# A change to a kernel

A Trainium2 kernel in raw Bass. Each change is traced through the code before it is run; then its result is given, and at the end why.

## The inputs

From the reference program:

~~~python
kernel_name = 'mk_conv_preact_d1_conv_nchw1024_r2_cbe761'
_drawn_inputs = setup_inputs
def setup_inputs(seed: int=0):
    np.random.seed(seed)
    _w = jnp.asarray
    def _rec_inputs():
        import jax
        import jax.numpy as jnp
        _gk = jax.random.key(seed)
        x = -8.268e-05 + 0.9999 * jax.random.normal(jax.random.fold_in(_gk, 1), (32, 512, 28, 28), jnp.float32)
        return x
    x = _rec_inputs()
    def _L0_conv_setup():
        import jax, jax.numpy as jnp
        import numpy as np
        GROUPS = 4
        WEIGHT_LEVELS = 16
        ACT_LEVELS = 16
        BN_EPS = 1e-05
        def ste_round(v):
            return v + jax.lax.stop_gradient(jnp.round(v) - v)
        key = jax.random.key(seed)
        k_x, k_w = jax.random.split(key)
        B, C, H, W = (32, 512, 28, 28)
        Cg = C // GROUPS
        x = jax.random.normal(k_x, (B, C, H, W), dtype=jnp.float32)
        weight = jax.random.normal(k_w, (C, Cg), dtype=jnp.float32) * 0.05
        return {'x': x, 'weight': weight, 'lW': jnp.float32(-0.15), 'uW': jnp.float32(0.15), 'lA': jnp.float32(-2.0), 'uA': jnp.float32(2.0), 'gamma': jnp.ones((C,), jnp.float32), 'beta': jnp.zeros((C,), jnp.float32), 'running_mean': jnp.zeros((C,), jnp.float32), 'running_var': jnp.ones((C,), jnp.float32)}
    _L0_conv_all = _L0_conv_setup()
    _L0_conv_in = {k: v for k, v in _L0_conv_all.items() if k in ('weight', 'lW', 'uW', 'lA', 'uA', 'gamma', 'beta', 'running_mean', 'running_var')}
    del _L0_conv_all
    return {'x': x, 'L0_conv_weight': _L0_conv_in['weight'], 'L0_conv_lW': _L0_conv_in['lW'], 'L0_conv_uW': _L0_conv_in['uW'], 'L0_conv_lA': _L0_conv_in['lA'], 'L0_conv_uA': _L0_conv_in['uA'], 'L0_conv_gamma': _L0_conv_in['gamma'], 'L0_conv_beta': _L0_conv_in['beta'], 'L0_conv_running_mean': _L0_conv_in['running_mean'], 'L0_conv_running_var': _L0_conv_in['running_var']}
def setup_inputs(seed=0):
    import zlib
    import numpy as np
    out = dict(_drawn_inputs(seed))
    spreads = {'L0_conv_gamma': (1.0, 0.2),
     'L0_conv_beta': (0.0, 0.28),
     'L0_conv_running_mean': (0.0, 0.271),
     'L0_conv_running_var': (1.0, 0.2)}
    factors = {}
    for name, (base, spread) in spreads.items():
        noise = np.random.default_rng([zlib.crc32(name.encode()), seed]).standard_normal(out[name].shape)
        drawn = base * np.exp(spread * noise) if base else spread * noise
        out[name] = jnp.asarray(drawn.astype(out[name].dtype))
    for name, factor in factors.items():
        out[name] = (out[name] * factor).astype(out[name].dtype)
    return out
~~~

## The kernel

This version passes the check below.

~~~python
from contextlib import ExitStack
import concourse.bass as bass
from concourse import mybir
ALU = mybir.AluOpType
ACT = mybir.ActivationFunctionType
AXIS = mybir.AxisListType
F32 = mybir.dt.float32
BF16 = mybir.dt.bfloat16
I16 = mybir.dt.int16
P = 128
CONV_GROUPS = 4
NORM_GROUPS = 32
NORM_EPS = 1e-5
BN_EPS = 1e-5
LEVELS = 16
TOP = float(LEVELS - 1)
RING = 12
PARTS = 3
AHEAD = 5
SINGLE = 2
HELPED = 4
ACT_STORES = 30
SETS = 3
SUBSETS = 4
DMA = 16
def fused_norm_quantised_conv(nc, x, weight, limits, channel_params, out):
    B, C, H, W = x.shape
    G = CONV_GROUPS
    HW = H * W
    HALF = HW // 2
    PER_NORM = C // NORM_GROUPS
    COUNT = HW // SUBSETS
    PAIRS = B // 2
    assert C == G * P and B % 2 == 0 and HALF <= nc.vector.BN_STATS_FMAX and HALF % 2 == 0
    x_v = x.rearrange("b (g p) h w -> b p g (h w)", p=P)
    out_v = out.rearrange("b (g p) h w -> b p g (h w)", p=P)
    def stats_on_dve(u):
        return 3 if u < 2 else 2
    def quant_on_act(n):
        return 2 if n == 0 else 3
    def affine_on_act(n):
        return 2 if n >= B - HELPED else 0
    def y_pool_until(n):
        return sum(G - affine_on_act(i) for i in range(n + 1))
    def y_act_until(n):
        return sum(affine_on_act(i) for i in range(n + 1))
    def q_act_until(n):
        return sum(quant_on_act(i) for i in range(n + 1))
    def q_pool_until(n):
        return sum(G - quant_on_act(i) for i in range(n + 1))
    def squares_until(u):
        return sum(2 * (G - stats_on_dve(i)) for i in range(u + 1))
    def squares_before(n):
        return sum(G - stats_on_dve(i // 2) for i in range(n))
    def halves_until(u):
        return sum(4 * stats_on_dve(i) for i in range(u + 1))
    def output_group(g):
        return (g + G - 1) % G
    with ExitStack() as ctx:
        def sb(name, shape, dtype):
            return ctx.enter_context(nc.sbuf_tensor(name, shape, dtype))
        def ps(name, shape, dtype):
            return ctx.enter_context(nc.psum_tensor(name, shape, dtype))
        def sem(name):
            return ctx.enter_context(nc.semaphore(name))
        images = sb("images", [P, RING, G, HW], F32)
        levels = sb("levels", [P, 2, G, HW], I16)
        codes = sb("codes", [P, 2, G, HW], BF16)
        stats = sb("stats", [P, 2, 2, G, SUBSETS, 3], F32)
        sums = sb("sums", [P, 2, 2, 2, G], F32)
        unused = sb("unused", [P, 2, HW], BF16)
        gmean = sb("gmean", [P, 2, 2, G], F32)
        dev = sb("dev", [P, 2, G, SUBSETS], F32)
        dev2 = sb("dev2", [P, 2, G, SUBSETS], F32)
        half_var = sb("half_var", [P, 2 * G], F32)
        std = sb("std", [P, 2, G], F32)
        rough = sb("rough", [P, 2, G], F32)
        newt = sb("newt", [P, 3, 2 * G], F32)
        three_halves = sb("three_halves", [P, 2 * G], F32)
        minus_half = sb("minus_half", [P, G], F32)
        norm = sb("norm", [P, 2, 2 * G], F32)
        scaled = sb("scaled", [P, 2, 2, 2 * G], F32)
        coef = sb("coef", [P, 2, 2, 2, 2 * G], F32)
        coef_mul = sb("coef_mul", [P, 2, 2], F32)
        coef_add = sb("coef_add", [P, 2, 2, 2 * G], F32)
        w_raw = sb("w_raw", [P, G, P], F32)
        w_lev = sb("w_lev", [P, G, P], I16)
        w_rest = sb("w_rest", [P, G, P], F32)
        w_t = sb("w_t", [P, PARTS, G, P], BF16)
        rows = sb("rows", [4 * G, P], F32)
        limit_row = sb("limit_row", [1, 4], F32)
        one_row = sb("one_row", [1, P], F32)
        cols = sb("cols", [P, 5, G], F32)
        bounds = cols[:, 4]
        w_rng = sb("w_rng", [P, 2], F32)
        a_rng = sb("a_rng", [P, 2], F32)
        bn = sb("bn", [P, 5, G], F32)
        floor = sb("floor", [P, G], F32)
        eps = sb("eps", [P, 2], F32)
        early = sb("early", [P, 1], F32)
        ident = sb("ident", [P, P], F32)
        avg = sb("avg", [P, P], F32)
        avg_one = sb("avg_one", [P, P], F32)
        avg_n = sb("avg_n", [P, P], F32)
        prod = ps("prod", [P, SETS, 2, 512], F32)
        mean_ps = ps("mean_ps", [P, 512], F32)
        var_ps = ps("var_ps", [P, 512], F32)
        prep_ps = prod[:, 0, 0].rearrange("p (g o) -> p g o", g=G)
        cols_ps = prod[:, 1, 0]
        first_loaded = [[sem(f"first_loaded{n}_{g}") for g in range(G)] for n in range(SINGLE)]
        x_loaded = [sem(f"x_loaded{j}") for j in range(RING)]
        stored = [sem(f"stored{j}") for j in range(RING)]
        rows_in = sem("rows_in")
        limits_in = sem("limits_in")
        weights_in = sem("weights_in")
        eps_done = sem("eps_done")
        consts_done = sem("consts_done")
        cols_turned = sem("cols_turned")
        cols_done = sem("cols_done")
        ranges_done = sem("ranges_done")
        floor_done = sem("floor_done")
        w_scaled = sem("w_scaled")
        w_turned = sem("w_turned")
        w_ready = sem("w_ready")
        prep_step = sem("prep_step")
        consts_step = sem("consts_step")
        bn_done = sem("bn_done")
        bn_summed = sem("bn_summed")
        summed = sem("summed")
        squared = sem("squared")
        mean_done = sem("mean_done")
        gmean_done = sem("gmean_done")
        dev_step = sem("dev_step")
        dev_done = sem("dev_done")
        var_done = sem("var_done")
        std_done = sem("std_done")
        rough_done = sem("rough_done")
        coef_step = sem("coef_step")
        coef_done = sem("coef_done")
        q_act = sem("q_act")
        q_pool = sem("q_pool")
        capped = sem("capped")
        multiplied = sem("multiplied")
        y_pool = sem("y_pool")
        y_act = sem("y_act")
        final = sem("final")
        block = ctx.enter_context(nc.Block())
        def wait_image(engine, n, g):
            if n < SINGLE:
                engine.wait_ge(first_loaded[n][g], DMA)
            else:
                engine.wait_ge(x_loaded[n % RING], DMA * (n // RING + (1 if n % RING >= SINGLE else 0)))
        @block.sync
        def _(sync):
            for n in range(SINGLE):
                for g in (0, G - 1, 1, 2):
                    sync.dma_start(images[:, n, g], x_v[n][:, g]).then_inc(first_loaded[n][g], DMA)
                if n == 0:
                    sync.dma_start(w_raw[:], weight.rearrange("(g o) i -> o g i", o=P)).then_inc(weights_in, DMA)
            def load(n):
                j = n % RING
                if n >= RING:
                    sync.wait_ge(stored[j], DMA * (n // RING))
                sync.dma_start(images[:, j], x_v[n]).then_inc(x_loaded[j], DMA)
            def store(n):
                sync.wait_ge(final, G * n + G)
                sync.dma_start(out_v[n], images[:, n % RING]).then_inc(stored[n % RING], DMA)
            for n in range(SINGLE, B):
                load(n)
            for n in range(ACT_STORES, B - 1):
                store(n)
            for g in range(G):
                o = output_group(g)
                sync.wait_ge(final, G * (B - 1) + g + 1)
                sync.dma_start(out_v[B - 1][:, o], images[:, (B - 1) % RING, o]).then_inc(stored[(B - 1) % RING], DMA)
            for j in range(RING):
                stores = len(range(j, B, RING)) + (G - 1 if j == (B - 1) % RING else 0)
                sync.wait_ge(stored[j], DMA * stores)
        @block.scalar
        def _(act):
            act.dma_start(rows[:], channel_params.rearrange("k (g p) -> (k g) p", p=P)).then_inc(rows_in, DMA)
            act.dma_start(limit_row[:], limits).then_inc(limits_in, DMA)
            act.wait_ge(eps_done, 1)
            nc.scalar.activation(early[:], eps[:, 0:1], ACT.Sqrt, bias=eps[:, 1:2])
            act.wait_ge(cols_turned, 1)
            nc.scalar.activation(cols[:], cols_ps[:, 0:5 * G], ACT.Identity).then_inc(cols_done, 1)
            def take_sum(n, g):
                u, j = n // 2, n % 2
                first = g == stats_on_dve(u)
                if first or n < SINGLE:
                    wait_image(act, n, g)
                if first and n:
                    act.wait_ge(squared, squares_before(n))
                if first and j == 0 and u >= 2:
                    act.wait_ge(dev_done, u - 1)
                    act.wait_ge(var_done, u - 1)
                nc.scalar.activation(unused[:, g % 2], images[:, n % RING, g], ACT.Identity, scale=1.0 / HW,
                                     accum_out=sums[:, u % 2, 0, j, g:g + 1]).then_inc(summed, 1)
            def take_squares(n, g):
                u, j = n // 2, n % 2
                act.wait_ge(summed, squares_before(n) + g - stats_on_dve(u) + 1)
                nc.scalar.activation(unused[:, g % 2], images[:, n % RING, g], ACT.Square, scale=-1.0,
                                     bias=sums[:, u % 2, 0, j, g:g + 1],
                                     accum_out=sums[:, u % 2, 1, j, g:g + 1]).then_inc(squared, 1)
            def copy_mean(u):
                act.wait_ge(mean_done, u + 1)
                if u >= 2:
                    act.wait_ge(coef_done, u - 1)
                nc.scalar.activation(gmean[:, u % 2], mean_ps[:, 0:2 * G], ACT.Identity).then_inc(gmean_done, 1)
            def deviation(u):
                act.wait_ge(var_done, u + 1)
                if u >= 1:
                    act.wait_ge(coef_done, u)
                nc.scalar.activation(half_var[:], var_ps[:, 0:2 * G], ACT.Identity, bias=eps[:, 1:2], scale=0.5)
                nc.scalar.activation(std[:], var_ps[:, 0:2 * G], ACT.Sqrt, bias=eps[:, 0:1]).then_inc(std_done, 1)
            def store(n):
                if 0 <= n < ACT_STORES:
                    act.wait_ge(final, G * n + G)
                    act.dma_start(out_v[n], images[:, n % RING]).then_inc(stored[n % RING], DMA)
            def quantise(n, g):
                u, j = n // 2, n % 2
                if g == 0 and j == 0:
                    act.wait_ge(coef_done, u + 1)
                if g == 0 and n >= 2:
                    act.wait_ge(capped, n - 1)
                nc.scalar.activation(levels[:, n % 2, g], images[:, n % RING, g], ACT.Relu,
                                     bias=coef[:, u % 2, 1, 0, G * j + g:G * j + g + 1],
                                     scale=coef[:, u % 2, 0, 0, G * j + g:G * j + g + 1]).then_inc(q_act, 1)
            def affine(n, g):
                u, j, o = n // 2, n % 2, output_group(g)
                act.wait_ge(q_act, q_act_until(n - 1) + o + 1)
                here = images[:, n % RING, o]
                nc.scalar.activation(here, here, ACT.Identity, bias=coef[:, u % 2, 1, 1, G * j + o:G * j + o + 1],
                                     scale=coef[:, u % 2, 0, 1, G * j + o:G * j + o + 1]).then_inc(y_act, 1)
            def image_sums(n):
                for g in range(stats_on_dve(n // 2), G):
                    take_sum(n, g)
            def image_squares(n):
                for g in range(stats_on_dve(n // 2), G):
                    take_squares(n, g)
            def image_stats(n):
                image_sums(n)
                image_squares(n)
            image_stats(0)
            image_stats(1)
            copy_mean(0)
            image_stats(2)
            deviation(0)
            image_stats(3)
            for g in range(quant_on_act(0)):
                quantise(0, g)
            for n in range(-1, B - 1):
                m = n + AHEAD
                if n % 2:
                    u = (n + 3) // 2
                    for g in range(quant_on_act(n + 2) if n + 2 < B else 0):
                        quantise(n + 2, g)
                        if g == 0 and u < PAIRS:
                            copy_mean(u)
                    store(n - 1)
                    if m < B:
                        image_sums(m)
                    if u < PAIRS:
                        deviation(u)
                    if m < B:
                        image_squares(m)
                    for g in range(G - affine_on_act(n + 1), G):
                        affine(n + 1, g)
                else:
                    for g in range(G - affine_on_act(n + 1), G):
                        affine(n + 1, g)
                    if m < B:
                        image_stats(m)
                    store(n - 1)
                    for g in range(quant_on_act(n + 2) if n + 2 < B else 0):
                        quantise(n + 2, g)
        @block.gpsimd
        def _(pool):
            step = [0]
            def chained(ins):
                step[0] += 1
                ins.then_inc(consts_step, 1)
                pool.wait_ge(consts_step, step[0])
            nc.gpsimd.memset(eps[:, 0:1], NORM_EPS)
            nc.gpsimd.memset(eps[:, 1:2], 0.5 * NORM_EPS).then_inc(eps_done, 1)
            nc.gpsimd.memset(three_halves[:], 1.5)
            nc.gpsimd.memset(one_row[:], 1.0)
            nc.gpsimd.memset(coef_add[:, 0, 0], 0.0)
            nc.gpsimd.memset(coef_add[:, 0, 1], 1.0)
            nc.gpsimd.memset(coef_mul[:, 0, 1:2], 1.0)
            nc.gpsimd.memset(coef_mul[:, 1, 1:2], -1.0)
            nc.gpsimd.memset(minus_half[:], -0.5)
            nc.gpsimd.memset(ident[:], 0.0)
            chained(nc.gpsimd.memset(avg_one[:], 1.0 / PER_NORM))
            nc.gpsimd.affine_select(out=ident[:], in_=ident[:], compare_op=ALU.not_equal, fill=1.0, base=0,
                                    pattern=[[-1, P]], channel_multiplier=1)
            blocks = avg_one[:].rearrange("p (b c) -> p b c", c=PER_NORM)
            chained(nc.gpsimd.affine_select(out=blocks, in_=blocks, compare_op=ALU.is_ge, fill=0.0, base=0,
                                            pattern=[[-PER_NORM, P // PER_NORM], [0, PER_NORM]], channel_multiplier=1))
            chained(nc.gpsimd.affine_select(out=blocks, in_=blocks, compare_op=ALU.is_ge, fill=0.0, base=PER_NORM - 1,
                                            pattern=[[PER_NORM, P // PER_NORM], [0, PER_NORM]], channel_multiplier=-1))
            nc.gpsimd.tensor_scalar(avg[:], avg_one[:], 1.0 / SUBSETS, None, ALU.mult)
            nc.gpsimd.tensor_scalar(avg_n[:], avg_one[:], 1.0 / HW, None, ALU.mult).then_inc(consts_done, 1)
            pool.wait_ge(cols_done, 1)
            chained(nc.gpsimd.tensor_scalar(bn[:, 0], cols[:, 3], BN_EPS, None, ALU.add))
            chained(nc.gpsimd.tensor_tensor(bn[:, 1], bn[:, 0], minus_half[:], ALU.pow))
            chained(nc.gpsimd.tensor_tensor(bn[:, 2], bn[:, 1], cols[:, 0], ALU.mult))
            nc.gpsimd.tensor_scalar(bn[:, 3], bn[:, 2], 1.0 / (TOP * TOP), None, ALU.mult)
            chained(nc.gpsimd.tensor_tensor(bn[:, 4], bn[:, 2], cols[:, 2], ALU.mult))
            nc.gpsimd.tensor_tensor(floor[:], bn[:, 4], cols[:, 1], ALU.subtract).then_inc(floor_done, 1)
            nc.gpsimd.tensor_tensor(coef_add[:, 1, 1].rearrange("p (j g) -> p j g", j=2),
                                    cols[:, 1].unsqueeze(1).to_broadcast([P, 2, G]),
                                    bn[:, 4].unsqueeze(1).to_broadcast([P, 2, G]), ALU.subtract)
            def deviations(u):
                k, par = stats_on_dve(u), u % 2
                pool.wait_ge(gmean_done, u + 1)
                if u >= 1:
                    pool.wait_ge(var_done, u)
                mean = gmean[:, par].unsqueeze(3)
                nc.gpsimd.tensor_tensor(dev[:, :, 0:k], stats[:, par, :, 0:k, :, 1],
                                        mean[:, :, 0:k].to_broadcast([P, 2, k, SUBSETS]), ALU.subtract)
                own = sums[:, par, 0].unsqueeze(3)
                nc.gpsimd.tensor_tensor(dev[:, :, k:G], own[:, :, k:G].to_broadcast([P, 2, G - k, SUBSETS]),
                                        mean[:, :, k:G].to_broadcast([P, 2, G - k, SUBSETS]),
                                        ALU.subtract).then_inc(dev_step, 1)
                pool.wait_ge(dev_step, u + 1)
                nc.gpsimd.tensor_tensor(dev2[:], dev[:], dev[:], ALU.mult).then_inc(dev_done, 1)
            LINKS = 6
            def linked(u, k, ins):
                ins.then_inc(coef_step, 1)
                pool.wait_ge(coef_step, LINKS * u + k)
            def coefficients(u):
                par = u % 2
                pool.wait_ge(rough_done, u + 1)
                if u >= 2:
                    pool.wait_ge(q_act, q_act_until(2 * u - 3))
                    if y_act_until(2 * u - 3):
                        pool.wait_ge(y_act, y_act_until(2 * u - 3))
                rough_ = rough[:].rearrange("p j g -> p (j g)")
                linked(u, 1, nc.gpsimd.tensor_tensor(newt[:, 0], rough_, rough_, ALU.mult))
                linked(u, 2, nc.gpsimd.tensor_tensor(newt[:, 1], newt[:, 0], half_var[:], ALU.mult))
                linked(u, 3, nc.gpsimd.tensor_tensor(newt[:, 2], three_halves[:], newt[:, 1], ALU.subtract))
                linked(u, 4, nc.gpsimd.tensor_tensor(norm[:, 0], newt[:, 2], rough_, ALU.mult))
                linked(u, 5, nc.gpsimd.tensor_tensor(norm[:, 1], gmean[:, par].rearrange("p j g -> p (j g)"), norm[:, 0],
                                                     ALU.mult))
                linked(u, 6, nc.gpsimd.tensor_tensor(scaled[:], norm[:].unsqueeze(2).to_broadcast([P, 2, 2, 2 * G]),
                                                     coef_mul[:].unsqueeze(3).to_broadcast([P, 2, 2, 2 * G]), ALU.mult))
                nc.gpsimd.tensor_tensor(coef[:, par], scaled[:], coef_add[:], ALU.add).then_inc(coef_done, 1)
            def affine(n, g):
                u, j, o = n // 2, n % 2, output_group(g)
                if o < quant_on_act(n):
                    pool.wait_ge(q_act, (q_act_until(n - 1) if n else 0) + o + 1)
                here = images[:, n % RING, o]
                nc.gpsimd.tensor_scalar(here, here, coef[:, u % 2, 0, 1, G * j + o:G * j + o + 1],
                                        coef[:, u % 2, 1, 1, G * j + o:G * j + o + 1], ALU.mult,
                                        ALU.add).then_inc(y_pool, 1)
            def quantise(n):
                u, j = n // 2, n % 2
                if j == 0:
                    pool.wait_ge(coef_done, u + 1)
                if n >= 2:
                    pool.wait_ge(capped, n - 1)
                for g in range(quant_on_act(n), G):
                    nc.gpsimd.tensor_scalar(levels[:, n % 2, g], images[:, n % RING, g],
                                            coef[:, u % 2, 0, 0, G * j + g:G * j + g + 1],
                                            coef[:, u % 2, 1, 0, G * j + g:G * j + g + 1], ALU.mult,
                                            ALU.add).then_inc(q_pool, 1)
            deviations(0)
            pool.wait_ge(ranges_done, 1)
            coefficients(0)
            quantise(0)
            for n in range(-1, B - 1):
                mine = G - affine_on_act(n + 1)
                if n % 2 == 0 and (n + 2) // 2 < PAIRS:
                    coefficients((n + 2) // 2)
                for g in range(mine):
                    affine(n + 1, g)
                    if n % 2 and g == 0 and (n + 3) // 2 < PAIRS:
                        deviations((n + 3) // 2)
                if n + 2 < B:
                    quantise(n + 2)
        @block.vector
        def _(dve):
            step = [0]
            def chained(ins):
                step[0] += 1
                ins.then_inc(prep_step, 1)
                dve.wait_ge(prep_step, step[0])
            def half_stats(n, g, h):
                u, j = n // 2, n % 2
                if h == 0 and (g == 0 or n < SINGLE):
                    wait_image(dve, n, g)
                if (j, g, h) == (0, 0, 0) and u >= 2:
                    dve.wait_ge(dev_done, u - 1)
                two = stats[:, u % 2, j, g, 2 * h:2 * h + 2].rearrange("p s k -> p (s k)")
                nc.vector.bn_stats(two, images[:, n % RING, g, h * HALF:(h + 1) * HALF]).then_inc(bn_done, 1)
            def sum_stats(u):
                k, par = stats_on_dve(u), u % 2
                dve.wait_ge(bn_done, halves_until(u))
                if u >= 2:
                    dve.wait_ge(var_done, u - 1)
                for what in range(2):
                    done = nc.vector.tensor_reduce(sums[:, par, what, :, 0:k], stats[:, par, :, 0:k, :, what + 1],
                                                   AXIS.X, ALU.add)
                done.then_inc(bn_summed, 1)
            def cap(n):
                dve.wait_ge(q_act, q_act_until(n))
                dve.wait_ge(q_pool, q_pool_until(n))
                nc.vector.tensor_scalar(codes[:, n % 2], levels[:, n % 2], 0.0, TOP, ALU.max, ALU.min).then_inc(capped, 1)
            def finish(n, g):
                o = output_group(g)
                k = G * n + g
                dve.wait_ge(multiplied, k + 1)
                two = images[:, n % RING, o].rearrange("p (h f) -> p h f", h=2)
                nc.vector.scalar_tensor_tensor(out=two, in0=prod[:, k % SETS, :, 0:HALF], scalar=floor[:, o:o + 1],
                                               in1=two, op0=ALU.max, op1=ALU.add).then_inc(final, 1)
            def image_stats(n):
                for g in range(stats_on_dve(n // 2)):
                    for h in range(2):
                        half_stats(n, g, h)
            def rough_rstd(u):
                dve.wait_ge(std_done, u + 1)
                nc.vector.reciprocal(rough[:], std[:]).then_inc(rough_done, 1)
            def group_stats(n, g):
                half_stats(n, g, 0)
                half_stats(n, g, 1)
            group_stats(0, 0)
            dve.wait_ge(cols_done, 1)
            nc.vector.tensor_tensor(w_rng[:, 0:1], bounds[:, 1:2], bounds[:, 0:1], ALU.subtract)
            chained(nc.vector.tensor_tensor(a_rng[:, 0:1], bounds[:, 3:4], bounds[:, 2:3], ALU.subtract))
            nc.vector.reciprocal(w_rng[:, 1:2], w_rng[:, 0:1])
            chained(nc.vector.reciprocal(a_rng[:, 1:2], a_rng[:, 0:1]))
            nc.vector.tensor_scalar(coef_mul[:, 0, 0:1], a_rng[:, 1:2], TOP, None, ALU.mult)
            nc.vector.tensor_scalar(coef_mul[:, 1, 0:1], a_rng[:, 1:2], -TOP, None, ALU.mult)
            nc.vector.tensor_scalar(coef_add[:, 1, 0], a_rng[:, 1:2].to_broadcast([P, 2 * G]), bounds[:, 2:3], -TOP,
                                    ALU.mult, ALU.mult).then_inc(ranges_done, 1)
            group_stats(0, 1)
            group_stats(0, 2)
            dve.wait_ge(weights_in, DMA)
            chained(nc.vector.tensor_scalar(w_rest[:], w_raw[:], bounds[:, 0:1], w_rng[:, 1:2], ALU.subtract, ALU.mult))
            chained(nc.vector.tensor_scalar(w_rest[:], w_rest[:], 0.0, 1.0, ALU.max, ALU.min))
            chained(nc.vector.tensor_scalar(w_lev[:], w_rest[:], TOP, None, ALU.mult))
            chained(nc.vector.tensor_scalar(w_rest[:], w_lev[:], 2.0, -TOP, ALU.mult, ALU.add))
            dve.wait_ge(floor_done, 1)
            for g in range(G):
                done = nc.vector.tensor_scalar(w_raw[:, g], w_rest[:, g], bn[:, 3, g:g + 1], None, ALU.mult)
            done.then_inc(w_scaled, 1)
            image_stats(1)
            sum_stats(0)
            dve.wait_ge(w_turned, 1)
            chained(nc.vector.tensor_copy(w_t[:, 0], prep_ps))
            chained(nc.vector.tensor_tensor(w_rest[:], prep_ps, w_t[:, 0], ALU.subtract))
            chained(nc.vector.tensor_copy(w_t[:, 1], w_rest[:]))
            nc.vector.tensor_tensor(w_t[:, 2], w_rest[:], w_t[:, 1], ALU.subtract).then_inc(w_ready, 1)
            group_stats(2, 0)
            group_stats(2, 1)
            rough_rstd(0)
            group_stats(2, 2)
            image_stats(3)
            sum_stats(1)
            cap(0)
            image_stats(4)
            for n in range(B):
                m = n + AHEAD
                finish(n, 0)
                finish(n, 1)
                if n == 0:
                    rough_rstd(1)
                if n + 1 < B:
                    cap(n + 1)
                finish(n, 2)
                if m < B:
                    half_stats(m, 0, 0)
                finish(n, 3)
                if m < B:
                    half_stats(m, 0, 1)
                    half_stats(m, 1, 0)
                    half_stats(m, 1, 1)
                    if m % 2 == 1:
                        sum_stats(m // 2)
                if n % 2 == 1 and (n + 3) // 2 < PAIRS:
                    rough_rstd((n + 3) // 2)
        @block.tensor
        def _(pe):
            pe.wait_ge(consts_done, 1)
            pe.wait_ge(rows_in, DMA)
            nc.tensor.transpose(cols_ps[:, 0:4 * G], rows[:], ident[0:4 * G, 0:4 * G])
            pe.wait_ge(limits_in, DMA)
            nc.tensor.matmul(cols_ps[:, 4 * G:5 * G], one_row[:], limit_row[:], start=True,
                             stop=True).then_inc(cols_turned, 1)
            def average_means(u):
                k, par = stats_on_dve(u), u % 2
                pe.wait_ge(bn_summed, u + 1)
                pe.wait_ge(squared, squares_until(u))
                if u >= 1:
                    pe.wait_ge(gmean_done, u)
                    pe.wait_ge(std_done, u)
                mean = mean_ps[:, 0:2 * G].rearrange("p (j g) -> p j g", g=G)
                nc.tensor.matmul(mean[:, :, 0:k], avg[:], sums[:, par, 0, :, 0:k], start=True, stop=True)
                nc.tensor.matmul(mean[:, :, k:G], avg_one[:], sums[:, par, 0, :, k:G], start=True,
                                 stop=True).then_inc(mean_done, 1)
                nc.tensor.matmul(var_ps[:, 0:2 * G], avg_n[:], sums[:, par, 1], start=True, stop=False)
            def average_deviations(u):
                pe.wait_ge(dev_done, u + 1)
                var = var_ps[:, 0:2 * G].rearrange("p (j g) -> p j g", g=G)
                for s in range(SUBSETS):
                    done = nc.tensor.matmul(var, avg[:], dev2[:, :, :, s], start=False, stop=(s == SUBSETS - 1))
                done.then_inc(var_done, 1)
            def wait_affine(n, g):
                if g < G - affine_on_act(n):
                    pe.wait_ge(y_pool, (y_pool_until(n - 1) if n else 0) + g + 1)
                else:
                    pe.wait_ge(y_act, y_act_until(n - 1) + g - (G - affine_on_act(n)) + 1)
            def multiply(n, g):
                k = G * n + g
                if g == 0:
                    pe.wait_ge(capped, n + 1)
                if k >= SETS:
                    pe.wait_ge(final, k - SETS + 1)
                for part in range(PARTS):
                    for h in range(2):
                        if (part, h) == (PARTS - 1, 1):
                            wait_affine(n, g)
                        done = nc.tensor.matmul(prod[:, k % SETS, h, 0:HALF], w_t[:, part, output_group(g)],
                                                codes[:, n % 2, g, h * HALF:(h + 1) * HALF],
                                                start=(part == 0), stop=(part == PARTS - 1))
                done.then_inc(multiplied, 1)
            pe.wait_ge(w_scaled, 1)
            for g in range(G):
                turned = nc.tensor.transpose(prep_ps[:, g], w_raw[:, g], ident[:])
            turned.then_inc(w_turned, 1)
            average_means(0)
            average_deviations(0)
            pe.wait_ge(w_ready, 1)
            for n in range(-1, B - 1):
                if n < 0:
                    average_means(1)
                    multiply(0, 0)
                    average_deviations(1)
                    multiply(0, 1)
                    multiply(0, 2)
                else:
                    if n % 2 and (n + 3) // 2 < PAIRS:
                        average_deviations((n + 3) // 2)
                    multiply(n + 1, 0)
                    multiply(n + 1, 1)
                    multiply(n + 1, 2)
                    if n % 2 == 0 and (n + 4) // 2 < PAIRS:
                        average_means((n + 4) // 2)
                multiply(n + 1, 3)
_LIMITS = ["L0_conv_lW", "L0_conv_uW", "L0_conv_lA", "L0_conv_uA"]
_CHANNEL_PARAMS = ["L0_conv_gamma", "L0_conv_beta", "L0_conv_running_mean", "L0_conv_running_var"]
def kernel(**inputs):
    import numpy as np
    import concourse.bacc as bacc
    from concourse.bass_utils import run_bass_kernel_spmd
    nc = bacc.Bacc("TRN2", target_bir_lowering=False, num_devices=1)
    arrays = {
        "in_x": np.ascontiguousarray(inputs["x"]),
        "in_weight": np.ascontiguousarray(inputs["L0_conv_weight"]),
        "in_limits": np.stack([np.asarray(inputs[n]).reshape(1) for n in _LIMITS], axis=1),
        "in_channel_params": np.stack([np.asarray(inputs[n]) for n in _CHANNEL_PARAMS]),
    }
    args = [nc.dram_tensor(n, a.shape, mybir.dt.from_np(a.dtype), kind="ExternalInput").ap() for n, a in arrays.items()]
    args.append(nc.dram_tensor("out", arrays["in_x"].shape, F32, kind="ExternalOutput").ap())
    fused_norm_quantised_conv(nc, *args)
    result = run_bass_kernel_spmd(nc, [arrays], core_ids=[0])
    return result.results[0]["out"]
~~~

## The check

Each version is built for the chip and then run in the instruction-level simulator with its race detector on. The run must end, and the outputs must be finite and agree with the reference within bounds. A version can fail by a data race, a semaphore race, a deadlock, NaN or inf, wrong values, a read of memory that it has not written, or a refusal by the build. The simulator fills memory that was never written with NaN and refuses most reads of bytes that still belong to an earlier tile.

## Change 1, to the kernel above

~~~diff
--- before.py
+++ after.py
@@ -520,7 +520,7 @@
                 for part in range(PARTS):
                     for h in range(2):
                         if (part, h) == (PARTS - 1, 1):
-                            wait_affine(n, g)
+                            pass
                         done = nc.tensor.matmul(prod[:, k % SETS, h, 0:HALF], w_t[:, part, output_group(g)],
                                                 codes[:, n % 2, g, h * HALF:(h + 1) * HALF],
                                                 start=(part == 0), stop=(part == PARTS - 1))
~~~

### Trace

1. There is one hunk, in `multiply` on the tensor queue. `wait_affine(n, g)`, which ran before the last matmul (part 2, h 1), becomes `pass`. It touches semaphores `y_pool` and `y_act`; indirectly it touches `multiplied` and the bytes of `images[:, n % RING, o]`. No shape, bank, operand or matmul flag changes.

2. What did the removed call wait for? For n = 0, g = 0 it was `pe.wait_ge(y_pool, 0 + 0 + 1)`; for n = 5, g = 2 it was y_pool >= 20 + 2 + 1 = 23. For n = 31 with `HELPED = 4`, `affine_on_act` is 2: g = 0 and 1 waited on y_pool, and g = 2 waited on y_act >= 6 + 0 + 1 = 7. The matmul itself reads `w_t` and `codes`, not `images`, so the wait served whoever waits on `multiplied`.

3. Who reads the affine result? `finish(n, g)` on the vector queue: `dve.wait_ge(multiplied, k + 1)`, then `scalar_tensor_tensor(out=two, ..., in1=two, ...)` with `two` a view of `images[:, n % RING, o]`. The writer is `affine`: `nc.gpsimd.tensor_scalar(here, here, ...)` with `.then_inc(y_pool, 1)`, or the activation with `.then_inc(y_act, 1)`. Both update the same bytes in place, on different engines. The group mapping is `output_group`: g = 0 gives o = 3 on both sides, so the overlap is total.

4. Does any other wait name these semaphores? `coefficients(u)` has `if y_act_until(2 * u - 3)`; the largest u is 15, so the argument is at most 27, where the count is 0 because the helped images begin at 28. No wait on y_act is emitted there, and none on y_pool stands elsewhere. Any surviving order must be transitive.

5. Can `cap` carry it? `cap(n)` waits `q_pool_until(n)`. Pool's order is `quantise(0)`; trip -1: `affine(0, 0)`, `deviations(1)`, `affine(0, 1..3)`, `quantise(1)`; trip 0: `coefficients(1)`, `affine(1, 0..3)`, `quantise(2)`. So `cap(0)`, with q_pool >= 4 - 2 = 2, is met by `quantise(0)`, which precedes `affine(0, 0)`. It gives nothing for image 0. `cap(1)` follows affine(0) on Pool, but the vector queue places it after `finish(0, 0)` and `finish(0, 1)`. It can cover only `finish(0, 2)` and `finish(0, 3)`.

6. Can the tensor queue carry it for `finish(0, 0)`? In trip -1 it runs `average_means(1)` (bn_summed 2, squared, gmean_done 1, std_done 1), then `multiply(0, 0)` (capped 1). None follows `affine(0, 0)`: gmean_done 1 comes from `copy_mean(0)`, and std_done 1 from `deviation(0)`, before `coefficients(0)`. The wait on dev_done 2, whose producer follows `affine(0, 0)`, is in `average_deviations(1)`, after the multiply that raises `multiplied` to 1. So `finish(0, 0)` waits for nothing behind that write.

7. Could earlier vector instructions supply it? `image_stats(4)` starts at u = 2 with dev_done >= 1, raised by `deviations(0)` before the loop. `sum_stats(1)` waits only for bn_done. `rough_rstd(1)` comes after `finish(0, 1)`. Nothing closes the gap; `affine(0, 0)` on Pool and `finish(0, 0)` on Vector remain unordered. The Trainium skill's architecture page says engines run in parallel and synchronise only through semaphores.

8. Middle trip, n = 5: `finish(5, 0)` follows `cap(5)`, met by `quantise(5)` in Pool trip 3, while `affine(5, 0)` is in trip 4. `finish(5, 0)` and its writer are again unordered by that path. Last image: no `cap(32)` exists, as `if n + 1 < B` fails, so no next cap covers any of its four finishes; groups 2 and 3 are written on the scalar queue.

9. Does the removal cause a block or upset the PSUM reuse? A deleted wait cannot add a cycle. `pe.wait_ge(final, k - SETS + 1)` still guards the three `prod` sets, and `multiplied` still rides on the last matmul of each product. Stores still wait for `final`; an affine arriving late could also overwrite a finished image, which would make values wrong on some schedule.

10. The finding is an unordered read and write pair, and a write and write pair, on `images[:, 0, 3]` from the first finish onward. It is absent from the synchronisation graph whatever the timing, so a race detector meets it first. Wrong values depend on which engine is slower and rank below it. The forecast is a data race.

Verdict before the run: it fails with a data race (chance of passing: 2 in 100).

### Result

The version failed with a data race.

~~~text
RaceCondition: Single-core race (core 0)
READ(images) without proper synchronization with prior op WRITE(images) which is Pool instruction #41, but this READ is only synchronized with Pool instructions through #40.
Prior Instruction I-796 :  PL TensorScalarPtr out=[dt.float32@images_set+2352:[[37632, 128], [1, 784]]] in=[dt.float32@images_set+2352:[[37632, 128], [1, 784]], dt.float32@coef_set+11:[[64, 128], [1, 1]], dt.float32@coef_set+27:[[64, 128], [1, 1]]] op0=AluOpType.mult reverse0=False op1=AluOpType.add reverse1=False apply_transpose=False is_tensor_scalar_addr=False is_scalar_tensor_tensor=False is_tensor_tensor_scan=False negate_second_output=False  update:S[y_pool]++1
Current Instruction I-1477 : DVE TensorScalarPtr wait:S[multiplied]>=1 out=[dt.float32@images_set+2352:[[37632, 128], [1, 784]]] in=[dt.float32@prod_set:[[3072, 128], [512, 2], [1, 392]], dt.float32@floor_set+3:[[4, 128], [1, 1]], dt.float32@images_set+2352:[[37632, 128], [1, 784]]] op0=AluOpType.max reverse0=False op1=AluOpType.add reverse1=False apply_transpose=False is_tensor_scalar_addr=False is_scalar_tensor_tensor=True is_tensor_tensor_scan=False negate_second_output=False  update:S[final]++1
~~~

## Trying a fix

Step 6 found this fault. Pool #41, I-796 (`y_pool`), is `affine(0, 0)` writing `images` at 2352, which is 3 * 784. DVE I-1477, `finish(0, 0)`, waits only for `multiplied` >= 1. The affine wait belongs in `finish`, leaving the tensor queue free of it.

~~~diff
--- before.py
+++ after.py
@@ -412,4 +412,8 @@
                 k = G * n + g
                 dve.wait_ge(multiplied, k + 1)
+                if g < G - affine_on_act(n):
+                    dve.wait_ge(y_pool, y_pool_until(n - 1) + g + 1)
+                else:
+                    dve.wait_ge(y_act, y_act_until(n - 1) + g - (G - affine_on_act(n)) + 1)
                 two = images[:, n % RING, o].rearrange("p (h f) -> p h f", h=2)
                 nc.vector.scalar_tensor_tensor(out=two, in0=prod[:, k % SETS, :, 0:HALF], scalar=floor[:, o:o + 1],
@@ -507,9 +511,4 @@
                     done = nc.tensor.matmul(var, avg[:], dev2[:, :, :, s], start=False, stop=(s == SUBSETS - 1))
                 done.then_inc(var_done, 1)
-            def wait_affine(n, g):
-                if g < G - affine_on_act(n):
-                    pe.wait_ge(y_pool, (y_pool_until(n - 1) if n else 0) + g + 1)
-                else:
-                    pe.wait_ge(y_act, y_act_until(n - 1) + g - (G - affine_on_act(n)) + 1)
             def multiply(n, g):
                 k = G * n + g
@@ -520,6 +519,4 @@
                 for part in range(PARTS):
                     for h in range(2):
-                        if (part, h) == (PARTS - 1, 1):
-                            pass
                         done = nc.tensor.matmul(prod[:, k % SETS, h, 0:HALF], w_t[:, part, output_group(g)],
                                                 codes[:, n % 2, g, h * HALF:(h + 1) * HALF],
~~~

Every `finish` now waits for its own affine on `y_pool` or `y_act`. For n = 0, g = 0 the count is 1; for n = 28, g = 2 it is `y_act` >= 1. Each semaphore has one producing queue, so later increments stay ordered. The vector queue already waited for these writes through `multiplied`, so no new cycle is expected. A hidden dependence on the tensor wait is the remaining risk; the other buffers have their own waits. Chance of passing: 95 in 100.

The patched version passed the check.

The run confirms that the two waits in `finish` order every affine before its finish and that nothing else relied on the tensor queue's wait; the patched version was not run on a chip. The patch cures the fault and keeps the whole change: the last matmul of a product no longer waits for the affine. No overlap is given up, since the original `finish` also came after its affine. Putting the wait back in `multiply` would undo the change.

## Why change 1 failed

The deciding rule comes from the code together with the Trainium skill's architecture page: engines run in parallel and synchronise only through semaphores. Before the change, `multiplied` implied the affine solely through `wait_affine(n, g)` ahead of the last matmul, for the first product at least. A chip is exposed too: `finish` could read the raw image, or the later affine could overwrite its result. Chip behaviour was not run.

The trace in hindsight. Steps 3 and 6 decided it, and they hold: both engines update the same bytes, and `multiply(0, 0)` waits for nothing behind the affine's write. Step 5 holds as well, with `cap(0)` reaching only `quantise(0)`. The result settles the image 0, group 3 pair. The pairs of step 8 for images 5 and 31, and the late overwrite of step 9, were not shown by the failing run; the patched version waits for the affine at every `finish`.

To carry over. When a wait is removed from a queue, check every queue that inherited the order through a later increment of that queue, whether or not the queue itself touches the guarded bytes. Each conflicting pair needs some other path; one pair without a path, in any trip, is a race.
